# Masked cross-attention with layer norms and a quantised LoRA feed-forward

A Trainium2 kernel in raw Bass, and a series of changes to it. Each change is traced through the code, then its result is given.

A setup block on every engine loads the weights, counts the mask's columns in `ps_a[:, 0, :]`, works out the first key of a 160-key window, and computes queries of the first batch ahead of time. A flag then sends all engines into a fast path over that window or a general path over all 1024 keys. The fast path runs 140 slots: the PE makes scores, weighted values and projection items, ScalarE the exponentials and high fp16 halves, VectorE the maxima and low halves, and GpSimd the gathers and splits. Projection items rotate through three PSUM banks, `p_item`, and scores alternate between the two halves of `ps_a`. Counting semaphores such as `item_made`, `item_done`, `scored` and `exp_made` order the engines.

## The inputs

The reference program's inputs, by name, type and shape:

~~~text
x: float32 [8, 512, 256]
ctx_1024: float32 [8, 1024, 256]
mask_1x1xSxS2_bk1: bool [1, 1, 512, 1024]
L0_xattn_w_q: float32 [256, 1024]
L0_xattn_w_k: float32 [256, 1024]
L0_xattn_w_v: float32 [256, 1024]
L0_xattn_w_o: float32 [1024, 256]
L0_ffn_kernel: float32 [256, 256]
L0_ffn_bias: float32 [256]
L0_ffn_a: float32 [256, 16]
L0_ffn_b: float32 [16, 256]
~~~

## The kernel

This version passes the check below. Parts that the changes do not touch are left out, as marked.

~~~python
import concourse.bass as bass
from concourse import mybir
from contextlib import ExitStack
fp32 = mybir.dt.float32
fp16 = mybir.dt.float16
i32 = mybir.dt.int32
u8 = mybir.dt.uint8
ALU = mybir.AluOpType
ACT = mybir.ActivationFunctionType
AX = mybir.AxisListType
P = 128
EPS = 1e-5
QMAX = 7.0
ROUND = 1.5 * 2.0 ** 23
LOWEST = -3.0e38
MASKED = -1.0e30
WINDOW = 160
REST = WINDOW - P
GROUP = P // REST
WS = 64.0
def xattn_ffn(nc, x, ctx_in, mask, w_q, w_k, w_v, w_o, kern, bias, lora_a, lora_b, out):
    B, S, D = x.shape
    K = ctx_in.shape[1]
    HD = w_q.shape[1]
    DH = 64
    H = HD // DH
    R = lora_a.shape[1]
    ST, KT, DT, HT = S // P, K // P, D // P, HD // P
    NG = H // GROUP
    PV_BEHIND, HALF_BUFS, TURN_BUFS = 3, 3, 4
    SCALE = DH ** -0.5
    F_EXP = SCALE / (WS * WS)
# ... lines 33 to 40 left out
    with es:
        def sb(name, shape, dt=fp32):
            return es.enter_context(nc.sbuf_tensor(name, shape, dt))
        def sem(name):
            return es.enter_context(nc.semaphore(name))
# ... lines 46 to 63 left out
        ARENA = 186 * 1024
        arena = sb("arena", [P, ARENA // 4])
        class Layout:
            def __init__(self):
                self.at = 0
# ... lines 69 to 174 left out
        ln_rstd = f.take([ST])
        ln_minus = f.take([ST])
        ln_shift = f.take([ST])
        t_stats = f.take([6])
        t_mv = f.take([2])
        t_var = f.take([1])
        t_minus = f.take([1])
        t_rstd = f.take([1])
        t_shift = f.take([1])
        MIXED, FIRST, END, START, T0, T1, T2, SLOT, HEAD = 0, 1, 2, 3, 4, 5, 6, 8, 10
        KEEP, REST_KEEP, REST_ROW, LEAD = 11, 12, 13, 14
        ps_a = es.enter_context(nc.psum_tensor("ps_a", [P, 2, 1024], fp32))
        gp_s = ps_a
        ps_b = [es.enter_context(nc.psum_tensor(f"ps_b{i}", [P, 512], fp32)) for i in range(4)]
        gp_t = ps_b[0:2]
        gp_o, gp_w = ps_b[2], ps_b[3]
        p_scores = [ps_a[:, i, :].rearrange("p (i n) -> p i n", i=2) for i in range(2)]
        p_max = [p_scores[i][:, 0, 2 * WINDOW:2 * WINDOW + GROUP] for i in range(2)]
        p_out = ps_b[0]
        p_lora, p_bias = ps_b[0], ps_a[:, 1, 512:1024]
        p_item = ps_b[1:4]
        p_max_row, p_max_all = ps_a[0:1, 1, 0:P], ps_a[:, 1, 256:257]
        ident_made = sem("ident_made")
        consts_made = sem("consts_made")
        w_loaded = sem("w_loaded")
        ffn_loaded = sem("ffn_loaded")
        mask_loaded = sem("mask_loaded")
        mask_cast = sem("mask_cast")
        counted = sem("counted")
        setup_dve = sem("setup_dve")
        ffn_max_part = sem("ffn_max_part")
        ffn_max_turned = sem("ffn_max_turned")
        ffn_max_row = sem("ffn_max_row")
        ffn_max_spread = sem("ffn_max_spread")
        ffn_max_all = sem("ffn_max_all")
        aT_made = sem("aT_made")
        aT_copied = sem("aT_copied")
        lora_made = sem("lora_made")
        bias_made = sem("bias_made")
        bias_copied = sem("bias_copied")
        lora_copied = sem("lora_copied")
        rows_made = sem("rows_made")
        setup_done = sem("setup_done")
        ffn_made = sem("ffn_made")
        g_setup = sem("g_setup")
        g_ones = sem("g_ones")
        gx_loaded = sem("gx_loaded")
        gc_loaded = sem("gc_loaded")
        g_dve = sem("g_dve")
        g_var = sem("g_var")
        g_rstd = sem("g_rstd")
        g_xn_made = sem("g_xn_made")
        g_item_made = sem("g_item_made")
        g_item_dve = sem("g_item_dve")
        g_item_act = sem("g_item_act")
        g_scores = sem("g_scores")
        g_masked = sem("g_masked")
        g_probs = sem("g_probs")
        g_probsT = sem("g_probsT")
        g_pT_dve = sem("g_pT_dve")
        g_pT_act = sem("g_pT_act")
        g_pv = sem("g_pv")
        g_inv_made = sem("g_inv_made")
        g_o_made = sem("g_o_made")
# ... lines 239 to 281 left out
        ITEMS = []
# ... lines 283 to 292 left out
        for t in range(KT):
            for c in range(HD // 512):
                ITEMS.append(("v", t, c))
        NI = len(ITEMS)
        assert NI % 2 == 0
        NU = ST * H
        TAIL = 5
        def item_evacuation(eng, kind, i, j, src, copy, scale_copy):
            if kind == "xT":
                return copy(g_xT[:, i, :], src[:, :])
            if kind == "cT":
                return copy(g_cT[:, i, j * 512:(j + 1) * 512], src[:, :])
            if kind == "q":
                return scale_copy(g_qT[:, i, :], src[:, :])
            if kind == "k":
                return copy(g_kT[:, i, j * 512:(j + 1) * 512], src[:, :])
            n = 512 // DH
            return copy(g_v[:, i, j * n:(j + 1) * n, 0:DH], src[:, :].rearrange("p (h d) -> p h d", h=n))
        NS = ST * NG
        NT = B * ST
        LAST = B * NS
        SLOTS = LAST + 3 * NG
        LANES = 3
        QUADS = B // GROUP
        PROJ = [["c", "x0"], [], ["x1"], ["k0", "k1"],
                ["k2", "k3"], [], ["q0"], ["q1"],
                ["q2", "q3"], [], ["q4"], ["q5"],
                ["q6", "q7"], [], ["v0"], ["v1"]]
        QUAD_ITEMS = {5: "h", 7: "r0", 11: "r1"}
        LATE = [[("n", 3)], [("w", 2)], [("f", 3), ("o0", 1)], [("o1", 1)]]
        K_TILES = 2
        AHEAD = ["x0", "x1"] + [f"q{i}" for i in range(6)]
        ALL_PROJ = AHEAD + ["h", "c", "q6", "k0", "q7", "k1", "k2", "k3", "v0", "v1", "r0", "r1"]
        SPLIT = ("o0", "o1", "n")
        def slot_items(k):
            proj = list(PROJ[k % NS]) if k < LAST - NS else []
            if k % (NS * GROUP) // NS == 2 and k < LAST - GROUP * NS and k % NS in QUAD_ITEMS:
                proj.append(QUAD_ITEMS[k % NS])
            late = [(name, k // NG - back) for name, back in LATE[k % NG] if 0 <= k // NG - back < NT]
            return proj, late
        items_at, hi_at = [len(ALL_PROJ)], [len(ALL_PROJ)]
        for k in range(SLOTS):
            proj, late = slot_items(k)
            assert len(proj) + len(late) <= LANES
            items_at.append(items_at[k] + len(proj) + len(late))
            hi_at.append(hi_at[k] + len(proj) + sum(name in SPLIT for name, _ in late))
        class Slot:
            def __init__(self, k):
                self.k = k
                self.u, self.batch, self.par = k % NS, k // NS, k // NS % 2
                self.t, self.g = self.u // NG, self.u % NG
                self.proj, self.late = slot_items(k)
                self.norm_ahead = k < LAST - 2 * NS
            def before(self):
                return Slot(self.k - 1)
            def bank(self, i):
                return (items_at[self.k] + i) % LANES
            def item(self, i, more=0):
                return items_at[self.k] + i + more
            def hi_item(self, i, more=0):
                return hi_at[self.k] + i + more
        class Start:
            k, batch, par, proj = -1, -1, 1, ALL_PROJ
            def item(self, i, more=0):
                return i + more
            hi_item = item
            def bank(self, i):
                return i % LANES
        W_ORDER = (0, 1, 2, 3)
        def split_low(eng, i):
            eng.wait_ge(scaled, W_ORDER.index(i) + 1)
            eng.tensor_tensor(w_lo[i], raw_w[i], w_hi[i], ALU.subtract).then_inc(split_lo[i], 1)
        def ffn_grid(dve):
            def link(ins, done):
                ins.then_inc(ffn_steps, 1)
                dve.wait_ge(ffn_steps, done)
            dve.wait_ge(ffn_max_all, 1)
            link(nc.vector.tensor_scalar(ffn_scale[:, 2:3], ffn_scale[:, 1:2], 1.0 / QMAX, None, ALU.mult), 1)
            link(nc.vector.reciprocal(ffn_scale[:, 3:4], ffn_scale[:, 2:3]), 2)
            link(nc.vector.tensor_scalar(ffn_t[:, :, :], ffn_w[:, :, :], ffn_scale[:, 3:4], ROUND, ALU.mult, ALU.add), 3)
        def ffn_weights(dve):
            def link(ins, done):
                ins.then_inc(ffn_steps, 1)
                dve.wait_ge(ffn_steps, done)
            link(nc.vector.tensor_scalar(ffn_w[:, :, :], ffn_t[:, :, :], ROUND, QMAX, ALU.subtract, ALU.min), 4)
            link(nc.vector.tensor_scalar(ffn_t[:, :, :], ffn_w[:, :, :], -8.0, ffn_scale[:, 2:3], ALU.max, ALU.mult), 5)
            dve.wait_ge(lora_copied, 1)
            nc.vector.tensor_tensor(ffn_w[:, :, :], ffn_t[:, :, :], lora, ALU.add).then_inc(ffn_made, 1)
        def rest_ready(batch):
            quad = batch // GROUP
            if quad == 0:
                return ALL_PROJ.index("h") + 1
            k = (quad * GROUP - 2) * NS + next(u for u in QUAD_ITEMS if QUAD_ITEMS[u] == "h")
            return items_at[k] + slot_items(k)[0].index("h") + 1
        def values_ready(batch):
            quad = batch // GROUP
            if quad == 0:
                return ALL_PROJ.index("r1") + 1
            k = (quad * GROUP - 2) * NS + next(u for u in QUAD_ITEMS if QUAD_ITEMS[u] == "r1")
            return items_at[k] + slot_items(k)[0].index("r1") + 1
        def fast_sp(sp):
            def turn_probs(k):
                sp.wait_ge(p_lo_made, k + 1)
                if k >= TURN_BUFS:
                    sp.wait_ge(pv_made, k - TURN_BUFS + 1)
                sp.dma_start_transpose(
                    pT[k % TURN_BUFS].rearrange("p i h q -> p (i h) q"),
                    p_half[k % HALF_BUFS].rearrange("p i h q -> p (i h q)")).then_inc(turned[k % TURN_BUFS], 16)
            def rest_values(batch):
                sp.wait_ge(item_done, values_ready(batch))
                if batch >= 2:
                    sp.wait_ge(pv_made, (batch - 1) * NS)
                rows = slice(REST * (batch % GROUP), REST * (batch % GROUP + 1))
                for i, src in enumerate((vs_hi, vs_lo, vs_hi)):
                    sp.dma_start(vr[batch % 2][REST * i:REST * (i + 1)], src[rows]).then_inc(vr_loaded[batch % 2], 16)
# ... lines 408 to 431 left out
        def gather(b):
                nc.gpsimd.indirect_dma_start(
                    out=c_in[b % 2], out_offset=None, in_=ctx_rows,
                    in_offset=bass.IndirectOffsetOnAxis(ap=key_rows[:, b, 0:1], axis=0)) \
                    .then_inc(gathered[b % 2], 16)
        def gather_rest(quad):
                nc.gpsimd.indirect_dma_start(
                    out=c_rest, out_offset=None, in_=ctx_rows,
                    in_offset=bass.IndirectOffsetOnAxis(ap=key_rows[:, quad, 1:2], axis=0)) \
                    .then_inc(rest_gathered, 16)
        def fast_pool(pool):
            def norm(n):
                pool.wait_ge(ln_var_made, n)
                nc.gpsimd.tensor_tensor(ln_rstd, ln_var, neg_half[:, :], ALU.pow).then_inc(ln_pow_made, 1)
                pool.wait_ge(ln_pow_made, n - 1)
                nc.gpsimd.tensor_tensor(ln_shift, ln_minus, ln_rstd, ALU.mult).then_inc(ln_rstd_made, 1)
            def rest_parts(i):
                return p_half[i][:, 2].rearrange("p e (c k) -> p e c k", c=P // REST)
            def split_probs(k):
# ... lines 451 to 462 left out
                pool.wait_ge(p_hi_made, 2 * k + 2)
                nc.gpsimd.tensor_tensor(rests[:, :, 2, :], rest, rests[:, :, 0, :], ALU.subtract).then_inc(p_lo_made, 1)
            split_low(nc.gpsimd, 2)
            split_low(nc.gpsimd, 0)
# ... lines 467 to 472 left out
            def slot(s):
# ... lines 474 to 476 left out
                if s.g == 2 and 0 <= tile < NT:
# ... lines 478 to 480 left out
                    nc.gpsimd.tensor_tensor(t_shift, t_minus, t_rstd, ALU.mult).then_inc(t_rstd_made, 1)
                    nc.gpsimd.tensor_tensor(x1b[tile % 2], x1, bias_all[:, :], ALU.add).then_inc(x1b_made, 1)
                if s.u == 1 and s.norm_ahead:
                    pool.wait_ge(item_made, ALL_PROJ.index("c") + 1 if s.batch == 0 else items_at[s.k - 1 - NS] + 1)
                    gather(s.batch + 2)
                if s.u == 2 and s.batch % GROUP == 1 and s.batch < B - GROUP:
# ... lines 487 to 492 left out
        def high(act, i):
            act.wait_ge(raw_loaded[i], 16)
            nc.scalar.activation(w_hi[i], raw_w[i], ACT.Copy, scale=WS).then_inc(split_hi, 1)
        def rescale(act, i):
            act.wait_ge(split_hi, W_ORDER.index(i) + 1)
            nc.scalar.activation(raw_w[i], raw_w[i], ACT.Copy, scale=WS).then_inc(scaled, 1)
        def fast_act(act):
            def item(s, i, name):
# ... lines 501 to 536 left out
            def exps(k):
                act.wait_ge(max_made, k + 1)
                if k >= 2:
                    act.wait_ge(p_lo_made, k - 1)
                for h in range(GROUP):
                    ins = nc.scalar.activation(probs[k % 2][:, h, :],
                                               p_scores[k % 2][:, h % 2, h // 2 * WINDOW:(h // 2 + 1) * WINDOW],
                                               ACT.Exp, bias=neg_max[k % 2][:, h:h + 1], scale=F_EXP)
                ins.then_inc(exp_made, 1)
            def norm_apply(t, n):
                act.wait_ge(ln_rstd_made, n)
                nc.scalar.activation(xn[:, t, :], x_in[:, t, :], ACT.Identity, bias=ln_shift[:, t:t + 1],
                                     scale=ln_rstd[:, t:t + 1]).then_inc(xn_made, 1)
            def tail_item(s, i, name):
                act.wait_ge(item_made, s.item(i, 1))
                bank = p_item[s.bank(i)]
                if name == "n":
                    ins = nc.scalar.activation(x2T_hi.rearrange("p t q -> p (t q)"), bank[:, 0:D], ACT.Copy)
                else:
                    m = slice(HT // 2 * int(name[1]), HT // 2 * (int(name[1]) + 1))
                    ins = nc.scalar.activation(oT_hi[:, m, :].rearrange("p t q -> p (t q)"), bank[:, :], ACT.Copy)
                ins.then_inc(item_hi, 1)
# ... lines 559 to 593 left out
        def fast_dve(dve):
            links = [0]
            def link(ins):
                links[0] += 1
                ins.then_inc(f_chain, 1)
                dve.wait_ge(f_chain, links[0])
# ... lines 600 to 602 left out
            def norm_stats(t, n):
                dve.wait_ge(x_loaded, n)
                ins = nc.vector.bn_stats(ln_stats[:, t, :], x_in[:, t, :])
                if t == ST - 1:
                    link(ins)
            def norm_var():
                nc.vector.memset(wait_slot[:, :], 0.0)
                for t in range(ST):
                    ins = nc.vector.bn_aggr(ln_mv[:, t, :], ln_stats[:, t, :])
                link(ins)
                nc.vector.tensor_scalar(ln_minus, ln_mv[:, :, 0], -1.0, None, ALU.mult)
                nc.vector.tensor_scalar(ln_var, ln_mv[:, :, 1], EPS, None, ALU.add).then_inc(ln_var_made, 1)
            def item(s, i, name):
                par = 1 - s.par
# ... lines 617 to 649 left out
            def maxima(k):
                dve.wait_ge(scored, k + 1)
                link(nc.vector.tensor_reduce(
                    p_max[k % 2].rearrange("p (i e) -> p e i", e=2),
                    p_scores[k % 2][:, :, 0:2 * WINDOW].rearrange("p e (i k) -> p e i k", i=2), AX.X, ALU.max,
                    negate=True))
                nc.vector.tensor_scalar(neg_max[k % 2], p_max[k % 2], F_EXP, None, ALU.mult).then_inc(max_made, 1)
            for i, name in enumerate(ALL_PROJ):
                if i < len(AHEAD) - 2:
# ... lines 659 to 676 left out
            def tail_item(s, i, name, tile):
                bank = p_item[s.bank(i)]
                if name in SPLIT:
                    split_before = sum(other in SPLIT for other, _ in s.late[:i - len(s.proj)])
                    dve.wait_ge(item_hi, s.hi_item(len(s.proj) + split_before, 1))
                else:
                    dve.wait_ge(item_made, s.item(i, 1))
# ... lines 684 to 688 left out
                elif name == "n":
                    nc.vector.tensor_tensor(x2T_lo.rearrange("p t q -> p (t q)"), bank[:, 0:D],
                                            x2T_hi.rearrange("p t q -> p (t q)"), ALU.subtract).then_inc(item_done, 1)
                elif name == "w":
                    dve.wait_ge(res_loaded[tile % 2], 16 * (tile // 2 + 1))
# ... lines 694 to 702 left out
                    nc.vector.tensor_scalar(t_minus, t_mv[:, 0:1], -1.0, None, ALU.mult)
                    nc.vector.tensor_scalar(t_var, t_mv[:, 1:2], EPS, None, ALU.add).then_inc(t_var_made, 1)
                else:
                    dve.wait_ge(x1b_made, tile + 1)
                    dve.wait_ge(out_stored[tile % 2], 16 * (tile // 2 + 1))
                    nc.vector.tensor_tensor(y[:, tile % 2], bank[:, 0:D], x1b[tile % 2], ALU.add).then_inc(out_made, 1)
                    dve.wait_ge(out_made, tile + 1)
                    dve.sem_inc(item_done, 1)
            def slot(s):
# ... lines 712 to 732 left out
                if s.k == 5:
                    dve.wait_ge(split_hi, 5)
                    nc.vector.tensor_tensor(f_ffn_lo, ffn_w[:, :, :], f_ffn_hi, ALU.subtract).then_inc(ffn_split, 1)
                if b:
                    for i, name in enumerate(b.proj[first:]):
# ... lines 738 to 745 left out
            for k in range(SLOTS):
                slot(Slot(k))
        def first_query(j, bank):
            w = raw_w[0].rearrange("p (t n) -> p t n", t=DT)
            for d in range(DT):
                mm = nc.tensor.matmul(bank[:, :], w[:, d, j * P:(j + 1) * P], xT_first[:, d, :], start=(d == 0),
                                      stop=(d == DT - 1))
            return mm
        def fast_pe(pe):
            def wt(i, half):
                return (w_hi, w_lo)[half][i].rearrange("p (t n) -> p t n", t=HT if i == 3 else DT)
            def halves(dst, terms, first=True, last=True):
                n = 3 * len(terms)
                for j, (a_hi, a_lo, b_hi, b_lo) in enumerate(terms):
                    for i, (a, c) in enumerate(((a_hi, b_hi), (a_hi, b_lo), (a_lo, b_hi))):
                        at = 3 * j + i
                        mm = nc.tensor.matmul(dst, a, c, start=(first and at == 0), stop=(last and at == n - 1))
                return mm
            def claim(s, i):
                if s.k >= 0 or i >= LANES:
                    pe.wait_ge(item_done, s.item(i, 1 - LANES))
                return p_item[s.bank(i)]
            def item(s, i, name):
                kind, j = name[0], int(name[1:] or 0)
                bank = claim(s, i)
                if kind == "c":
                    b = s.batch + 1
                    pe.wait_ge(gathered[b % 2], 16 * (b // 2 + 1))
                    for d in range(DT):
                        mm = nc.tensor.transpose(bank[:, d * P:(d + 1) * P], c_in[b % 2][:, d * P:(d + 1) * P],
                                                 ident[:, :])
                elif kind == "h":
                    pe.wait_ge(rest_gathered, 16 * ((s.batch + 2) // GROUP + 1))
                    for d in range(DT):
                        mm = nc.tensor.transpose(bank[:, d * P:(d + 1) * P], c_rest[:, d * P:(d + 1) * P], ident[:, :])
                elif kind == "x":
                    pe.wait_ge(xn_made, ST * (s.batch + 2))
                    for t in range(ST):
                        mm = nc.tensor.transpose(bank[:, t * P:(t + 1) * P], xn[:, t, j * P:(j + 1) * P], ident[:, :])
                elif kind == "k":
                    a, z = K_TILES * j, K_TILES * (j + 1)
                    for m in range(a, z):
                        cols = slice(m * P, (m + 1) * P)
                        mm = halves(bank[:, (m - a) * WINDOW:(m - a + 1) * WINDOW],
                                    [(wt(1, 0)[:, d, cols], wt(1, 1)[:, d, cols], cT_hi[:, d, :],
                                      cT_lo[:, d, :]) for d in range(DT)])
                elif kind == "q" and s.k < 0:
                    mm = first_query(j, bank)
                elif kind == "q":
                    if s.batch == 0 and j == 0:
                        pe.wait_ge(split_lo[0], 1)
                    cols = slice(j * P, (j + 1) * P)
                    mm = halves(bank[:, :], [(wt(0, 0)[:, d, cols], wt(0, 1)[:, d, cols], xT_hi[:, d, :],
                                              xT_lo[:, d, :]) for d in range(DT)])
                else:
                    high, low = (cT_hi, cT_lo) if kind == "v" else (rT_hi, rT_lo)
                    cols = slice(j * 512, (j + 1) * 512)
                    mm = halves(bank[:, :], [(high[:, d, 0:P], low[:, d, 0:P], wt(2, 0)[:, d, cols],
                                              wt(2, 1)[:, d, cols]) for d in range(DT)])
                mm.then_inc(item_made, 1)
            def queries_done(batch, grp):
                last = f"q{2 * grp + 1}"
                if batch == 0:
                    return max(ALL_PROJ.index(last), ALL_PROJ.index(f"k{grp}")) + 1
                u = next(u for u in range(NS) if last in PROJ[u])
                return Slot((batch - 1) * NS + u).item(PROJ[u].index(last), 1)
            def scores(k):
                par, t, grp = k // NS % 2, k % NS // NG, k % NG
                if t == 0:
                    pe.wait_ge(item_done, queries_done(k // NS, grp))
                if k >= 2:
                    pe.wait_ge(exp_made, k - 1)
                elif k == 1:
                    pe.wait_ge(bias_copied, 1)
                    pe.wait_ge(ffn_max_all, 1)
                for i in range(2):
                    m = 2 * grp + i
                    for q_half, k_half in ((0, 0), (0, 1), (1, 0)):
                        for e in range(2):
                            own = slice(e * DH, (e + 1) * DH)
                            mm = nc.tensor.matmul(p_scores[k % 2][:, e, i * WINDOW:(i + 1) * WINDOW],
                                                  f_q[par][own, q_half, m, t * P:(t + 1) * P],
                                                  f_k[par][own, k_half, m, :],
                                                  start=(q_half + k_half == 0), stop=(q_half == 1))
                mm.then_inc(scored, 1)
            def weighted_values(k):
                par, grp = k // NS % 2, k % NG
                pe.wait_ge(turned[k % TURN_BUFS], 16 * (k // TURN_BUFS + 1))
                if k == 0:
                    pe.wait_ge(lora_copied, 1)
                if k % NS == 0:
                    pe.wait_ge(vr_loaded[par], 16 * 3 * (k // NS // 2 + 1))
                if k >= 1:
                    pe.wait_ge(attn_made, k)
                turn, cols = pT[k % TURN_BUFS], DH + 1
                for e in range(GROUP):
                    h, dst = grp * GROUP + e, p_out[:, e * cols:(e + 1) * cols]
                    halves(dst, [(turn[:, 0, e, :], turn[:, 1, e, :], v_hi[par][:, h, :], v_lo[par][:, h, :])],
                           last=False)
# ... lines 845 to 847 left out
            for i, name in enumerate(ALL_PROJ):
                if i < len(AHEAD):
                    continue
                if name in ("k0", "v0"):
                    pe.wait_ge(split_lo[{"k0": 1, "v0": 2}[name]], 1)
                if name == "k0":
                    pe.wait_ge(item_done, ALL_PROJ.index("c") + 1)
# ... lines 855 to 860 left out
            def tail_item(s, i, name, tile):
                bank = claim(s, i)
                if name[0] == "o":
                    pe.wait_ge(attn_made, NG * tile + (2 if name == "o0" else 4))
                    for m in range(HT // 2):
                        c = int(name[1]) * HT // 2 + m
                        mm = nc.tensor.transpose(bank[:, m * P:(m + 1) * P],
                                                 attn[tile % 2][:, c * P:(c + 1) * P], ident[:, :])
                elif name == "w":
                    if tile == 0:
                        pe.wait_ge(split_lo[3], 1)
                    pe.wait_ge(item_done, items_at[s.k - 1])
                    mm = halves(bank[:, 0:D], [(oT_hi[:, m, :], oT_lo[:, m, :], wt(3, 0)[:, m, :],
# ... lines 874 to 885 left out
            def slot(s):
                if s.k < LAST - 2:
                    scores(s.k + 2)
                if 0 <= s.k - PV_BEHIND < LAST:
                    weighted_values(s.k - PV_BEHIND)
                for i, name in enumerate(s.proj):
                    item(s, i, name)
                for i, (name, tile) in enumerate(s.late):
                    tail_item(s, len(s.proj) + i, name, tile)
            for k in range(SLOTS):
                slot(Slot(k))
        def after_setup(eng):
            for i in range(4):
                eng.wait_ge(raw_loaded[i], 16)
            eng.wait_ge(x_loaded, 32)
            eng.wait_ge(scaled, 3)
            eng.wait_ge(split_lo[1], 1)
            eng.wait_ge(gathered[0], 16)
            eng.wait_ge(rest_gathered, 16)
            eng.wait_ge(item_hi, len(AHEAD))
            eng.wait_ge(lora_copied, 1)
            eng.wait_ge(bias_copied, 1)
            eng.wait_ge(ffn_made, 1)
            eng.wait_ge(xn_made, ST)
        def general_sp(sp):
            after_setup(sp)
# ... lines 912 to 922 left out
        def general_pool(pool):
            after_setup(pool)
            nc.gpsimd.memset(g_v[:, :, :, DH:DH + 1], 1.0).then_inc(g_ones, 1)
            with pool.Fori(0, B) as b:
                pool.wait_ge(g_var, b * (ST + 1) + 1)
                nc.gpsimd.tensor_tensor(rstd[:, :], var_eps[:, :], neg_half[:, :], ALU.pow).then_inc(g_rstd, 1)
                for t in range(ST):
                    pool.wait_ge(g_var, b * (ST + 1) + (t + 2))
                    nc.gpsimd.tensor_tensor(rstd[:, 0:1], var_eps[:, 0:1], neg_half[:, 0:1],
                                            ALU.pow).then_inc(g_rstd, 1)
                    pool.wait_ge(g_x1_made, b * ST + (t + 1))
                    nc.gpsimd.tensor_tensor(g_x1b[:, :], g_x1[:, :], bias_all[:, :], ALU.add).then_inc(g_x1b_made, 1)
        def general_act(act):
            after_setup(act)
# ... lines 937 to 953 left out
        def general_dve(dve):
# ... lines 955 to 959 left out
            dve.wait_ge(g_setup, 1)
            nc.vector.tensor_scalar(g_mask, g_mask, MASKED, None, ALU.mult).then_inc(g_setup, 1)
            dve.wait_ge(g_setup, 2)
            nc.vector.tensor_reduce(g_nan, g_mask, AX.X, ALU.max).then_inc(g_setup, 1)
# ... lines 964 to 966 left out
            LINKS = ST + 1 + NU + ST * 2
            with dve.Fori(0, B) as b:
                chain[0] = 0
                base = b * LINKS
                def link(ins, apart=False):
                    chain[0] += 1
                    ins.then_inc(g_dve, 1)
                    dve.wait_ge(g_dve, base + chain[0])
                    if apart:
                        nc.vector.memset(wait_slot[:, :], 0.0)
# ... lines 977 to 982 left out
                link(ins)
                nc.vector.tensor_scalar(var_eps[:, :], mean_var[:, :, 1], EPS, None, ALU.add).then_inc(g_var, 1)
                dve.wait_ge(g_rstd, b * (ST + 1) + 1)
                for t in range(ST):
                    nc.vector.tensor_scalar(g_xn[:, t, :], g_x[:, t, :], mean_var[:, t, 0:1], rstd[:, t:t + 1],
                                            ALU.subtract, ALU.mult).then_inc(g_xn_made, 1)
                for n in range(0, NI, 2):
                    kind, i, j = ITEMS[n]
# ... lines 991 to 994 left out
                def mask_scores(u):
                    t = u // H
                    dve.wait_ge(g_scores, b * NU + (u + 1))
                    dve.wait_ge(g_probs, b * NU + (u + 1))
                    nc.vector.memset(wait_slot[:, :], 0.0)
                    link(nc.vector.tensor_tensor_reduce(
                        out=g_s[:, :], in0=gp_s[:, u % 2, :], in1=g_mask[:, t, :], scale=1.0, scalar=LOWEST,
                        op0=ALU.add, op1=ALU.max, accum_out=g_max[:, 0:1]))
                    nc.vector.tensor_scalar(g_max[:, 1:2], g_max[:, 0:1], -1.0, None, ALU.mult).then_inc(g_masked, 1)
                def norm_heads(u):
                    h = u % H
                    dve.wait_ge(g_pv, b * NU + (u + 1))
                    dve.wait_ge(g_o_made, b * NU + (u + 1))
                    nc.vector.reciprocal(g_inv[:, :], gp_o[:, DH:DH + 1]).then_inc(g_inv_made, 1)
                    dve.wait_ge(g_inv_made, b * NU + (u + 1))
                    nc.vector.tensor_scalar(g_o[:, h * DH:(h + 1) * DH], gp_o[:, 0:DH], g_inv[:, :],
                                            g_nan[:, u // H:u // H + 1], ALU.mult, ALU.add).then_inc(g_o_made, 1)
                mask_scores(0)
                for u in range(NU):
# ... lines 1014 to 1019 left out
                    if u % H == H - 1:
# ... lines 1021 to 1035 left out
                        nc.vector.tensor_scalar(g_x2[:, :], g_x1[:, :], mean_var[:, 0, 0:1], rstd[:, 0:1],
                                                ALU.subtract, ALU.mult).then_inc(g_x2_made, 1)
                        dve.wait_ge(g_tail_made, b * (ST * TAIL) + (TAIL * t + 4))
                        nc.vector.tensor_copy(g_x2T[:, :, :].rearrange("p t q -> p (t q)"), gp_w[:, 0:D]) \
# ... lines 1040 to 1046 left out
        def general_pe(pe):
# ... lines 1048 to 1057 left out
            with pe.Fori(0, B) as b:
                for n, (kind, i, j) in enumerate(ITEMS):
                    dst = gp_t[n % 2]
                    pe.wait_ge(g_item_dve if n % 2 == 0 else g_item_act, b * (NI // 2) + (n // 2 + 1))
                    if kind == "xT":
                        for t in range(ST):
# ... lines 1064 to 1089 left out
                def scores(u):
                    t, h = u // H, u % H
                    lo = DH * (h % 2)
                    for c in range(K // 512):
                        mm = nc.tensor.matmul(gp_s[:, u % 2, c * 512:(c + 1) * 512],
                                              g_qT[lo:lo + DH, h // 2, t * P:(t + 1) * P],
                                              g_kT[lo:lo + DH, h // 2, c * 512:(c + 1) * 512], start=True, stop=True)
                    mm.then_inc(g_scores, 1)
                pe.wait_ge(g_masked, b * NU + 1)
                scores(0)
                for u in range(NU):
# ... lines 1101 to 1115 left out
                    if u % H == H - 1:
# ... lines 1117 to 1143 left out
                        mm.then_inc(g_tail_made, 1)
        def path(eng, fast, general):
            eng.wait_ge(setup_done, 1)
            with eng.If(eng.value_load(flag[0:1, 0:1], min_val=0, max_val=1)):
                fast(eng)
            with eng.Else():
                general(eng)
        @block.sync
        def _(sp):
            sp.dma_start(mask_u8[:, :, :], mask_v).then_inc(mask_loaded, 16)
            sp.dma_start(x_in, x_v[0]).then_inc(x_loaded, 16)
            for i in W_ORDER:
                sp.dma_start(raw_w[i].rearrange("p (t n) -> p t n", t=HT if i == 3 else DT),
                             (w_q, w_k, w_v, w_o)[i].rearrange("(t p) n -> p t n", p=P)).then_inc(raw_loaded[i], 16)
            sp.wait_ge(xn_made, ST)
            sp.dma_start(x_in, x_v[1]).then_inc(x_loaded, 16)
            path(sp, fast_sp, general_sp)
# ... lines 1161 to 1195 left out
            def query_high(j):
                i = ALL_PROJ.index(f"q{j}")
                act.wait_ge(item_made, i + 1)
                nc.scalar.activation(f_q[0][:, 0, j, :], p_item[i % LANES][:, :], ACT.Copy).then_inc(item_hi, 1)
# ... lines 1200 to 1222 left out
        def _(dve):
            steps = [0]
            def link(ins):
                steps[0] += 1
                ins.then_inc(setup_dve, 1)
                dve.wait_ge(setup_dve, steps[0])
            dve.wait_ge(mask_loaded, 16)
            for t in range(ST - 1):
                nc.vector.tensor_copy(mask_h[:, t, :], mask_u8[:, t, :]).then_inc(mask_cast, 1)
            dve.wait_ge(x_loaded, 16)
            for t in range(ST):
                ins = nc.vector.bn_stats(ln_stats[:, t, :], x_in[:, t, :])
            link(ins)
            for t in range(ST):
                ins = nc.vector.bn_aggr(ln_mv[:, t, :], ln_stats[:, t, :])
            link(ins)
            nc.vector.tensor_scalar(ln_var, ln_mv[:, :, 1], EPS, None, ALU.add).then_inc(ln_var_made, 1)
            def col(i):
                return span[:, i:i + 1]
            dve.wait_ge(ffn_loaded, 64)
            nc.vector.tensor_reduce(ffn_scale[:, 0:1], ffn_w[:, :, :].rearrange("p t n -> p (t n)"), AX.X, ALU.max,
                                    apply_absolute_value=True).then_inc(ffn_max_part, 1)
            dve.wait_ge(consts_made, 7)
            link(nc.vector.tensor_scalar(col(T0), col(SLOT), 1.0 / REST, -0.5 * (REST - 1) / REST, ALU.mult,
                                         ALU.add))
            link(nc.vector.tensor_scalar(col(HEAD), col(T0), ROUND, ROUND, ALU.add, ALU.subtract))
            link(nc.vector.tensor_scalar(col(T0), col(HEAD), -float(REST), col(SLOT), ALU.mult, ALU.add))
            link(nc.vector.tensor_scalar(key_left, key_left, -0.125, None, ALU.mult))
            link(nc.vector.tensor_scalar(col(SLOT + 1), col(T0), float(P), None, ALU.add))
            dve.wait_ge(ln_rstd_made, 1)
            for t in range(ST):
                nc.vector.tensor_scalar(xn[:, t, :], x_in[:, t, :], ln_mv[:, t, 0:1], ln_rstd[:, t:t + 1],
                                        ALU.subtract, ALU.mult).then_inc(xn_made, 1)
            def query_low(j):
                i = ALL_PROJ.index(f"q{j}")
                dve.wait_ge(item_hi, i + 1)
                nc.vector.tensor_tensor(f_q[0][:, 1, j, :], p_item[i % LANES][:, :], f_q[0][:, 0, j, :],
                                        ALU.subtract).then_inc(item_done, 1)
            def row_numbers(j):
                link(nc.vector.tensor_scalar(scratch, key_no, col(SLOT + j), None, ALU.is_equal))
                link(nc.vector.tensor_tensor_reduce(out=scratch, in0=ps_a[:, 0, :], in1=scratch, scale=1.0, scalar=0.0,
                                                    op0=ALU.mult, op1=ALU.add, accum_out=col(T2)))
                link(nc.vector.tensor_scalar(col(KEEP + j), col(T2), S - 0.5, None, ALU.is_lt))
                link(nc.vector.tensor_scalar(col(T0), col(SLOT + j), col(FIRST), col(KEEP + j), ALU.subtract,
                                             ALU.mult))
                link(nc.vector.tensor_tensor(col(T1), col(T0), col(FIRST), ALU.add))
            dve.wait_ge(counted, 1)
            link(nc.vector.tensor_tensor_reduce(out=scratch, in0=ps_a[:, 0, :], in1=key_left, scale=1.0, scalar=-LOWEST,
                                                op0=ALU.add, op1=ALU.min, accum_out=col(T0)))
            link(nc.vector.tensor_scalar(col(LEAD), col(T0), 8.0, float(K), ALU.mult, ALU.add))
            link(nc.vector.tensor_scalar(col(FIRST), col(LEAD), float(K - 1), 0.0, ALU.min, ALU.max))
            link(nc.vector.tensor_scalar(col(START), col(FIRST), float(K - WINDOW), None, ALU.min))
            link(nc.vector.tensor_scalar(span[:, SLOT:SLOT + 2], span[:, SLOT:SLOT + 2], col(START), None, ALU.add))
            row_numbers(0)
            nc.vector.tensor_scalar(key_rows[:, :, 0], batch_row[:, :, 0], col(T1), None, ALU.add).then_inc(rows_made, 1)
            dve.wait_ge(item_hi, DT)
            dve.sem_inc(item_done, DT)
# ... lines 1280 to 1282 left out
            nc.vector.tensor_scalar(key_rows[:, 0:QUADS, 1], batch_row[:, 0:B:GROUP, 1], col(REST_ROW), None,
                                    ALU.add).then_inc(rows_made, 1)
            query_low(1)
            link(nc.vector.tensor_scalar(key_no, key_no, -0.125, None, ALU.mult))
# ... lines 1287 to 1299 left out
            dve.wait_ge(ffn_max_turned, 1)
            nc.vector.tensor_reduce(ffn_scale[0:1, 1:2], p_max_row, AX.X, ALU.max).then_inc(ffn_max_row, 1)
            dve.wait_ge(ffn_max_spread, 1)
            nc.vector.tensor_copy(ffn_scale[:, 1:2], p_max_all).then_inc(ffn_max_all, 1)
            path(dve, fast_dve, general_dve)
        @block.tensor
        def _(pe):
# ... lines 1307 to 1330 left out
            def query(j):
                i = ALL_PROJ.index(f"q{j}")
                if i >= LANES:
                    pe.wait_ge(item_done, max(i + 1 - LANES, DT))
                first_query(j, p_item[i % LANES]).then_inc(item_made, 1)
            pe.wait_ge(item_hi, DT)
            pe.wait_ge(scaled, 1)
            query(0)
            pe.wait_ge(ffn_max_part, 1)
            nc.tensor.transpose(p_max_row, ffn_scale[:, 0:1], ident[:, :]).then_inc(ffn_max_turned, 1)
            for j in range(1, 4):
                query(j)
# ... lines 1343 to 1348 left out
_INS = ['x', 'ctx_1024', 'mask_1x1xSxS2_bk1', 'L0_xattn_w_q', 'L0_xattn_w_k', 'L0_xattn_w_v', 'L0_xattn_w_o',
        'L0_ffn_kernel', 'L0_ffn_bias', 'L0_ffn_a', 'L0_ffn_b']
_OUTS = [((8, 512, 256), 'float32')]
def kernel(**inputs):
# ... lines 1353 to 1358 left out
    for name in _INS:
        a = _np.ascontiguousarray(inputs[name])
        arrays[f"in_{name}_dram"] = a
        args.append(nc.dram_tensor(f"in_{name}_dram", a.shape, _mybir.dt.from_np(a.dtype), kind="ExternalInput").ap())
    for i, (shape, dtype) in enumerate(_OUTS):
        dt = _mybir.dt.from_np(_np.dtype(dtype))
        args.append(nc.dram_tensor(f"out_{i}_dram", shape, dt, kind="ExternalOutput").ap())
# ... lines 1366 to 1370 left out
~~~

## The check

Each version is built for the chip and then run in the instruction-level simulator with its race detector on. The run must end, and the outputs must be finite and agree with the reference within bounds. A version can fail by a data race (a PSUM bank conflict among them), a semaphore race, a deadlock, NaN or inf, wrong values, a read of memory that it has not written, or a refusal by the build. The simulator fills memory that was never written with NaN and refuses most reads of bytes that still belong to an earlier tile.

## Change 1, to the kernel above

~~~diff
--- before.py
+++ after.py
@@ -193,7 +193,7 @@
         p_out = ps_b[0]
         p_lora, p_bias = ps_b[0], ps_a[:, 1, 512:1024]
         p_item = ps_b[1:4]
-        p_max_row, p_max_all = ps_a[0:1, 1, 0:P], ps_a[:, 1, 256:257]
+        p_max_row, p_max_all = ps_a[0:1, 0, 0:P], ps_a[:, 0, 512:513]
         ident_made = sem("ident_made")
         consts_made = sem("consts_made")
         w_loaded = sem("w_loaded")
@@ -817,6 +817,7 @@
                     pe.wait_ge(exp_made, k - 1)
                 elif k == 1:
                     pe.wait_ge(bias_copied, 1)
+                else:
                     pe.wait_ge(ffn_max_all, 1)
                 for i in range(2):
                     m = 2 * grp + i
~~~

The change moves `p_max_row` and `p_max_all` from the second half of `ps_a` to the first, and makes `scores(0)` instead of `scores(1)` wait on `ffn_max_all`. Two things are to be checked: whether every read of the counts in `ps_a[:, 0, :]` by `row_numbers` precedes the writes of `p_max_row` and `p_max_all`, and whether `scores(0)` overwrites `p_scores[0]` only after `p_max_all` is copied.

On the Vector queue `ffn_max_part` is raised by the `tensor_reduce` into `ffn_scale[:, 0:1]`, ahead of `dve.wait_ge(counted, 1)`. Behind that wait `row_numbers(0)` reads `ps_a[:, 0, :]`, 1024 columns on 128 partitions. On the PE the transpose into `p_max_row` follows `pe.wait_ge(item_hi, DT)`, `pe.wait_ge(scaled, 1)`, `query(0)` and `pe.wait_ge(ffn_max_part, 1)`. Item `q0` has index 2, below `LANES`, so `query(0)` adds no wait. None of these waits counts a Vector instruction as late as `row_numbers(0)`.

`p_max_row` is now `ps_a[0:1, 0, 0:P]`, the first 512 bytes of bank 0 on partition 0. The PE can write there while VectorE reads the same bank and quadrant, which the Trainium skill's PSUM page calls an unarbitrated collision. Partition 0's first 128 counts can also be replaced before they are read.

For the second place, `scores(0)` takes the new `else` and waits on `ffn_max_all`, raised by the copy of `p_max_all`. That place holds; the unordered transpose is a data race on `ps_a`.

Verdict: it fails with a data race.

Result: the version failed with a data race.

~~~text
PsumBankConflict: PSUM bank conflict (core 0): PE WRITE(ps_a) and the earlier DVE READ(ps_a) both use PSUM bank 0, partitions 0-31, and nothing orders them: the earlier instruction is DVE instruction #30 and engine PE is only synchronized with DVE instructions through #22. Two engines may not access one 2048-byte PSUM bank within the same 32-partition quadrant at the same time, reads included and whether or not their bytes overlap (here partitions 0-127 on DVE and 0-0 on PE): the bank is one single-ported RAM per partition and the hardware does not arbitrate. On trn2 the NEFF runs to completion and NRT reports TRAINIUM_NC_ERROR_TYPE_PSUM_COLLISION (NRT_EXEC_COMPLETED_WITH_ERR, code 1004), a colliding read can return corrupted data and a colliding Activation or DVE write is mostly dropped; measured for every pairing of a PE write, an Activation read or write and a DVE read or write in one block, clean across quadrants and across banks. Order the two with a semaphore wait, or put them on different banks. (neuron-cc's scheduler fences such pairs, in a pass concourse does not run; Tile serializes the accesses to each PSUM bank.)
[cut]
~~~

## Change 2, to the kernel above

~~~diff
--- before.py
+++ after.py
@@ -789,11 +789,7 @@
                         mm = halves(bank[:, (m - a) * WINDOW:(m - a + 1) * WINDOW],
                                     [(wt(1, 0)[:, d, cols], wt(1, 1)[:, d, cols], cT_hi[:, d, :],
                                       cT_lo[:, d, :]) for d in range(DT)])
-                elif kind == "q" and s.k < 0:
-                    mm = first_query(j, bank)
                 elif kind == "q":
-                    if s.batch == 0 and j == 0:
-                        pe.wait_ge(split_lo[0], 1)
                     cols = slice(j * P, (j + 1) * P)
                     mm = halves(bank[:, :], [(wt(0, 0)[:, d, cols], wt(0, 1)[:, d, cols], xT_hi[:, d, :],
                                               xT_lo[:, d, :]) for d in range(DT)])
@@ -817,6 +813,7 @@
                     pe.wait_ge(exp_made, k - 1)
                 elif k == 1:
                     pe.wait_ge(bias_copied, 1)
+                else:
                     pe.wait_ge(ffn_max_all, 1)
                 for i in range(2):
                     m = 2 * grp + i
~~~

The change computes every query item in `fast_pe` with `halves`, drops the `first_query` branch and the wait on `split_lo[0]` there, and moves the `ffn_max_all` wait to `scores(0)`. Two things are to be checked: whether `xT_hi` and `xT_lo` hold the first batch when `q6` and `q7` of `ALL_PROJ` read them, and whether `w_lo[0]` is completely written before any query matmul reads it.

`q6` and `q7` stand at indices 10 and 12 of `ALL_PROJ`, and `fast_pe` computes them with `Start`, where `k` is -1. The first batch's transposed rows are in `xT_first`, which `first_query` multiplies by fp32 `raw_w[0]`. For that batch's `x0` and `x1` the Vector setup does `dve.sem_inc(item_done, DT)`, a bare increment of 2 with no subtraction attached, and `fast_pe` skips both by `continue`. Its next `x` items are in slots 0 and 2, behind both queries, and carry the second batch.

So `q6` reads `xT_hi` before the halves exist. Those bytes of `arena` hold the NaN fill or fp32 words. The low half of an fp32 word, read as fp16, turns mantissa bits into an exponent, and all ones there is NaN or inf.

`w_lo[0]` is a second fault: `split_low(nc.gpsimd, 0)` raises `split_lo[0]`, and with the dropped line no printed PE wait is on it; the wait at `k0`, index 11, is on `split_lo[1]`. `halves` starts with `(a_hi, b_hi)`, so `xT_hi` is met first and the non-finite values enter there.

Verdict: it produces NaN or inf.

Result: the version produced NaN or inf.

~~~text
NonfiniteError: arena has 1010 nan elements, 1.5411376953125%
~~~

## Change 3, to the kernel above

~~~diff
--- before.py
+++ after.py
@@ -817,6 +817,7 @@
                     pe.wait_ge(exp_made, k - 1)
                 elif k == 1:
                     pe.wait_ge(bias_copied, 1)
+                else:
                     pe.wait_ge(ffn_max_all, 1)
                 for i in range(2):
                     m = 2 * grp + i
~~~

The change puts the wait on `ffn_max_all` under a new `else`, so that `scores(0)` performs it and the `k == 1` branch of `scores(1)` waits only on `bias_copied`. Two things are to be checked: whether `scores(1)` still overwrites `p_max_row` and `p_max_all` only after `ffn_max_all` is raised, and whether `ffn_max_all` can be raised without anything that `scores(0)` or later PE work must first produce.

`p_max_row` and `p_max_all` lie in `ps_a[:, 1, 0:512]`, the `e` = 0 half of `p_scores[1]`, so `scores(1)` is the writer to hold back. `scored` is one running count, and `maxima(k)` takes `k + 1` of it as group `k`, so the PE issues group 0 first. `scores(0)` now stops that stream at `pe.wait_ge(ffn_max_all, 1)`, and by the Trainium skill's PSUM page matmuls start in program order. `ffn_max_all` comes from the copy that reads `p_max_all`; the reduce over `p_max_row` is ahead of it in the FIFO Vector queue. Both reads precede `scores(1)`, and `bias_copied` still guards `p_bias`.

`scores(0)` first waits for `item_done` >= `queries_done(0, 0)`, which is max(3, 11) + 1 = 12. `fast_dve` takes up `ALL_PROJ` at index `len(AHEAD) - 2` = 6, and VectorE enters it behind the copy that raises `ffn_max_all`. A count of 12 already needs Vector work behind that copy. `scored` is awaited by `maxima` inside `fast_dve`, also behind it, so the moved wait closes no circle.

Verdict: it passes the check.

Result: the version passed the check.
